# A change to a kernel

A Trainium2 kernel in raw Bass. Each change is traced through the code before it is run; then its result is given, and at the end why.

## The inputs

From the reference program:

~~~python
kernel_name = 'mk_vit_tower_postln_d1_tok_img256_r4_00addf'
~~~

The reference program's inputs, by name, type and shape:

~~~text
x: float32 [4, 64, 128, 64]
L0_tok_W: float32 [64, 1152]
L0_attn_Wq: float32 [64, 64]
L0_attn_bq: float32 [64]
L0_attn_Wk: float32 [64, 64]
L0_attn_bk: float32 [64]
L0_attn_Wv: float32 [64, 64]
L0_attn_bv: float32 [64]
L0_attn_Wo: float32 [64, 64]
L0_attn_bo: float32 [64]
L0_ffn_sW1: float32 [64, 64]
L0_ffn_sb1: float32 [64]
L0_ffn_sW2: float32 [64, 128]
L0_ffn_sb2: float32 [128]
L0_ffn_sW3: float32 [128, 64]
L0_ffn_sb3: float32 [64]
L0_ffn_eW1: float32 [4, 64, 128]
L0_ffn_eb1: float32 [4, 128]
L0_ffn_eW2: float32 [4, 128, 64]
L0_ffn_eb2: float32 [4, 64]
L0_ffn_eW3: float32 [4, 64, 64]
L0_ffn_eb3: float32 [4, 64]
L0_ffn_gW: float32 [64, 4]
L0_ffn_gb: float32 [4]
~~~

## The kernel

This version passes the check below. Parts that the changes do not touch are left out, as marked.

~~~python
from contextlib import ExitStack
import concourse.bass as bass
from concourse import mybir
F32 = mybir.dt.float32
BF16 = mybir.dt.bfloat16
ALU = mybir.AluOpType
ACT = mybir.ActivationFunctionType
AX = mybir.AxisListType
B, C, T, V = 4, 64, 128, 64
PATCH, STRIDE, NPATCH = 16, 8, 16
RF = PATCH + 2
CG = 4
N = V * NPATCH
D, H, DH = 64, 4, 16
NT = N // 128
HALF = N // 2
E = 4
SCALE = float(DH) ** -0.5
CLIP = 10000.0
EPS = 1e-5
TERMS_Q = (0, 1, 2, 0, 1, 0)
TERMS_K = (2, 1, 0, 1, 0, 0)
RUNS = ((0, 3), (3, 5), (5, 6))
KS = 16 * len(TERMS_Q)
KM = KS + 3
KW = 96
# ... lines 27 to 32 left out
    PACK[_name] = (_rows, _at, _cols)
    _at += _cols
PACK_COLS = _at
TOKEN_COLS = PACK["wqk"][1]
STAGES = H * NT
T23_AT, TURN_OUTPUT_AT, OUTPUT_AT, R1T_AT, VAR1_AT, NORM1_AT, H1T_AT = 3, 4, 5, 6, 7, 8, 9
TOKENS_AT = {7: (0, 4), 8: (4, 8)}
CLIP_AT, QK_AT, LOGITS_AT, V_AT = 9, 10, 11, 12
SHARE_AT, RANK_AT, CHOOSE_AT, GATES_AT = 12, 13, 14, 15
WEIGH_AT = {19: 0, 25: 1}
LAST_AT, R2T_AT, T01_AT, VAR2_AT, NORM2_AT = 26, 27, 28, 29, 30
FFN_STEPS = [("s1", 0), ("s1", 1)] + [(k, ch) for ch in range(2) for k in ("e0", "e1", "e2", "e3", "s2", "p0", "p1")]
STEP_STAGES = (10, 10, 11, 12, 13, 14, 15, 16, 17, 18, 19, 20, 21, 22, 23, 24)
FFN_AT = {_s: [k for k, at in zip(FFN_STEPS, STEP_STAGES) if at == _s] for _s in range(STAGES)}
assert FFN_AT[LOGITS_AT]
AHEAD1 = 8
def _head_tiles(who, h):
    return [(who, "sm", h, m, c) for m in range(NT) for c in range(2)]
_n0, _n1 = _head_tiles("n", 0), _head_tiles("n", 1)[:AHEAD1]
NEXT_MAX = _n0[2:] + _n1[:2] + [("n", "t", 0)] + _n1[2:]
# ... lines 53 to 56 left out
FIRST_MAX = _n0[:2] + NEXT_MAX
COUNTS = (3, 3, 2, 2, 2, 2, 2, 2, 2, 2, 2, 2, 2, 2, 2, 2, 2, 2, 2, 2, 2, 2, 3, 2, 3, 2, 2, 2, 2, 2, 2, 2)
BESIDE = {}
for _s in range(STAGES):
    BESIDE[_s], _line = _line[:COUNTS[_s]], _line[COUNTS[_s]:]
assert not _line
SM_SEQ, R_SEQ = [], []
for _s in range(STAGES):
    SM_SEQ += BESIDE[_s] + ([("n", "qk", 0), ("n", "qk", 1)] if _s == QK_AT else [])
    R_SEQ += [("a", "st", _s, c) for c in range(2)] + [("p", *k) for k in FFN_AT.get(_s, ())]
    R_SEQ += [("p", "l3")] if _s == LAST_AT else []
_of_stage = (("p", "t23", T23_AT), ("p", "aot", TURN_OUTPUT_AT), ("p", "wo", OUTPUT_AT), ("p", "r1t", R1T_AT),
             ("p", "h1t", H1T_AT), ("p", "gt", GATES_AT), ("p", "r2t", R2T_AT), ("p", "gl", LOGITS_AT),
             ("n", "tok", min(TOKENS_AT)), ("n", "v", V_AT), ("a", "t01", T01_AT))
M_SEQ = [e[:2] for e in sorted(_of_stage, key=lambda e: e[2])]
PROLOGUE = {"sm": [("n", "qk", 0), ("n", "qk", 1)] + FIRST_MAX, "r": [], "m": [("n", "tok"), ("n", "v")]}
SEQ = {"sm": SM_SEQ, "r": R_SEQ, "m": M_SEQ}
assert len(SM_SEQ) % 2 == 0 and len(R_SEQ) % 3 == 0
class Turn:
    def __init__(self, p, a, n, kind):
        self.p, self.a, self.n, self.kind = p, a, n, kind
        have = [k for k, v in (("p", p), ("a", a), ("n", n)) if v is not None]
        self.seq = PROLOGUE if kind == "prologue" else {r: [e for e in q if e[0] in have] for r, q in SEQ.items()}
        self.start = {}
        for r, q in SEQ.items():
# ... lines 82 to 85 left out
            self.start[r] = {"prologue": 0, "first": first, "loop": second, "last": last, "epilogue": after}[kind]
    def bank(self, ring, key, banks):
        return (self.start[ring] + self.seq[ring].index(key)) % banks
    def uses(self, ring, key=None):
        n = self.start[ring] + (self.seq[ring].index(key) if key else 0)
        return n + len(SEQ[ring]) * self.p if self.kind == "loop" else n
def run_turns(engine, turn):
    turn(Turn(None, 0, 1, "first"))
    with engine.Fori(0, B - 2) as b:
        turn(Turn(b, b + 1, b + 2, "loop"))
    turn(Turn(B - 2, B - 1, None, "last"))
    turn(Turn(B - 1, None, None, "epilogue"))
PROLOGUE_TURN = Turn(None, None, 0, "prologue")
DVE_STEPS = 32
NPT = 4
def vit_layer(nc, x, pack, out):
    with ExitStack() as ctx:
        def sb(name, shape, dt=F32):
            return ctx.enter_context(nc.sbuf_tensor(name, shape, dt))
        def sem(name):
            return ctx.enter_context(nc.semaphore(name))
        banks = [ctx.enter_context(nc.psum_tensor(f"bank{i}", [128, 512], F32)) for i in range(8)]
        sm_bank, r_bank, ot_bank, m_bank = banks[0:2], banks[2:5], banks[5:7], banks[7]
        m_bf = m_bank[:, :].bitcast(BF16)
        qk_dram = nc.dram_tensor("qk_dram", (2, 3 * DH, H * N), BF16)
        mx_dram = nc.dram_tensor("mx_dram", (H, NT, 3, 128), BF16)
        gate_dram = nc.dram_tensor("gate_dram", (E, N), F32)
        pk = sb("pk", [128, PACK_COLS])
        def w(name, r0=0, r1=None):
            rows, at, cols = PACK[name]
            return pk[r0:rows if r1 is None else r1, at:at + cols]
        ident = w("ident")
        ident_bf = sb("ident_bf", [128, 128], BF16)
        mt = sb("mt", [64, CG * 16 * PATCH])
        wtok = sb("wtok", [128, 8, 64])
        xs = sb("xs", [128, NPATCH + 1, 4 * V])
        raw = sb("raw", [128, N])
        vst = sb("vst", [128, NT, D])
        comb = sb("comb", [128, N])
        hc = sb("hc", [KW, N])
        vv = sb("vv", [128, NT, H, 32])
# ... lines 127 to 135 left out
        osb = sb("osb", [128, H, 256])
# ... lines 137 to 167 left out
        token_packed = sem("token_packed")
        packed, x_in, stack01_in, stack23_in, mrow_out, mrow_in = (
            sem(n) for n in ("packed", "x_in", "stack01_in", "stack23_in", "mrow_out", "mrow_in"))
        parts_out, gate_out, gate_in, y_out = (sem(n) for n in ("parts_out", "gate_out", "gate_in", "y_out"))
        ones_set, ident_set, mt_full, mt_read, wt_full, wt_read, pool_set = (
            sem(n) for n in ("ones_set", "ident_set", "mt_full", "mt_read", "wt_full", "wt_read", "pool_set"))
        sm_full, sm_free, r_full, r_free, m_full = (sem(n) for n in ("sm_full", "sm_free", "r_full", "r_free", "m_full"))
        res_done, p1_done, rest_done, p2_done, p3_done = (
            sem(n) for n in ("res_done", "p1_done", "rest_done", "p2_done", "p3_done"))
        raw_done, hc_done, pv_done, osb_done, ao_done = (
            sem(n) for n in ("raw_done", "hc_done", "pv_done", "osb_done", "ao_done"))
        max_done, mpart_done, comb_done, r1_done = (sem(n) for n in ("max_done", "mpart_done", "comb_done", "r1_done"))
        xc_done, sq_done, var_done, rstd_done, h1_done, h1t_done, y_done = (
            sem(n) for n in ("xc_done", "sq_done", "var_done", "rstd_done", "h1_done", "h1t_done", "y_done"))
        logits_done, val_done, vv_done = (sem(n) for n in ("logits_done", "val_done", "vv_done"))
        gl_done, gd_done, ge_done, gu_done, gw_done, gwt_done, e2g_done = (
            sem(n) for n in ("gl_done", "gd_done", "ge_done", "gu_done", "gw_done", "gwt_done", "e2g_done"))
        dve_step = sem("dve_step")
        block = ctx.enter_context(nc.Block())
        x_v = x.rearrange("b c (n g j) v -> b g c n (j v)", n=NPATCH, g=2, j=4)
        x_last = x[:, :, T - 1, :]
        out_v = out.rearrange("b (v g i) o -> b g v (i o)", v=V, g=2, i=NT)
        @block.sync
        def _(sp):
            def load_x(b):
                for g in range(2):
                    sp.dma_start(xs[64 * g:64 * g + 64, 0:NPATCH, :], x_v[b, g]).then_inc(x_in, 16)
                    for j in range(4):
                        sp.dma_start(xs[64 * g:64 * g + 64, NPATCH, V * j:V * j + V], x_last[b]).then_inc(x_in, 16)
            def parts_to_dram(b, first=False):
                if not first:
                    sp.wait_ge(stack23_in, 96 * b)
                for part, done in enumerate((p1_done, p2_done, p3_done)):
                    sp.wait_ge(done, 2 * b + 2)
                    for side in range(2):
                        place = (2 - part if side else part) * DH
                        sp.dma_start(qk_dram[side, place:place + DH, :].rearrange("d (h n) -> (d h) n", h=H),
                                     parts[64 * side:64 * side + 64, part, :]).then_inc(parts_out, 16)
            def stacks(b, h0):
                sp.wait_ge(parts_out, 96 * (b + 1))
                for side, dst in enumerate((qst, kst)):
                    for t0, t1 in RUNS:
                        r0 = DH * (2 - TERMS_K[t0] if side else TERMS_Q[t0])
                        arrived = stack23_in if h0 else stack01_in
                        sp.dma_start(dst[DH * t0:DH * t1, h0:h0 + 2, :].rearrange("p h n -> p (h n)"),
                                     qk_dram[side, r0:r0 + DH * (t1 - t0), N * h0:N * h0 + 2 * N]).then_inc(arrived, 16)
            def max_rows(b, h):
                sp.wait_ge(mpart_done, H * b + h + 1)
                sp.dma_start(mx_dram[h], mpart[:, h % 2, :, :]).then_inc(mrow_out, 16)
                sp.wait_ge(mrow_out, 16 * (H * b + h + 1))
                sp.dma_start(qst[KS:KM, h, :].rearrange("p (j n) -> p j n", j=NT),
                             mx_dram[h].rearrange("j t n -> t j n")).then_inc(mrow_in, 16)
            def gates(b):
                sp.wait_ge(gwt_done, b + 1)
                sp.dma_start(gate_dram.ap().rearrange("e (i n) -> (e i) n", i=NT), gwt[:, :]).then_inc(gate_out, 16)
                sp.wait_ge(gate_out, 16 * (b + 1))
                for e in range(E):
                    sp.dma_start(wgb[64 * (e % 2):64 * (e % 2) + 64, e // 2, :],
                                 gate_dram[e:e + 1, :].to_broadcast([64, N])).then_inc(gate_in, 16)
                sp.dma_start(h1t[KW:KW + E, :], gate_dram.ap()).then_inc(gate_in, 16)
            def store(b):
                sp.wait_ge(y_done, b + 1)
                for g in range(2):
                    sp.dma_start(out_v[b, g], y[64 * g:64 * g + 64, :, :].rearrange("p i o -> p (i o)")).then_inc(y_out, 16)
            def turn(t):
                p, a, n = t.p, t.a, t.n
                if p is not None and a is not None:
                    sp.wait_ge(r_full, t.uses("r"))
                    stacks(a, 2)
                if n is not None:
                    sp.wait_ge(raw_done, 2 * a + 2)
                    load_x(n)
                if a is not None:
# ... lines 241 to 266 left out
        def _(pool):
            for n, (dst, value) in enumerate((
                    (hc[64:KW, :], 0.0), (h1t[64:KW, :], 0.0), (s1o[64:KW, :, :], 0.0),
                    (hc[64:65, :], 1.0), (h1t[64:65, :], 1.0), (s1o[64:65, :, :], 1.0), (vv[:, :, :, 16:32], 1.0),
                    (kst[KS:KM, :, :], 1.0), (halfpow[:, :], -0.5))):
                if n:
                    pool.wait_ge(pool_set, n)
                pool.memset(dst, value).then_inc(pool_set, 1)
            pool.wait_ge(pool_set, 9)
            pool.memset(zero[:, :], 0.0).then_inc(rstd_done, 1)
            pool.wait_ge(rstd_done, 1)
            def third_parts(b, first=False):
                if not first:
                    pool.wait_ge(res_done, b)
                for c in range(2):
                    s = slice(c * HALF, (c + 1) * HALF)
                    pool.wait_ge(p2_done, 2 * b + c + 1)
                    pool.tensor_tensor(parts[:, 2, s], rest[:, s], parts[:, 1, s], ALU.subtract).then_inc(p3_done, 1)
            def rstd(n):
                pool.wait_ge(var_done, n + 1)
                pool.tensor_tensor(st[:, 4, :], st[:, 3, :], halfpow[:, :], ALU.pow).then_inc(rstd_done, 1)
            def turn(t):
                p, a, n = t.p, t.a, t.n
                if a is not None:
                    if p is not None:
                        pool.wait_ge(rstd_done, 2 * p + 1)
                        pool.wait_ge(pv_done, H * NT * a)
                    pool.wait_ge(val_done, a + 1)
                    kept = vst[:, :, :].rearrange("p i (h d) -> p (i h) d", d=DH)
                    pool.tensor_tensor(vv[:, :, :, 0:DH].rearrange("p i h d -> p (i h) d"), kept,
                                       zero[:, :].unsqueeze(2).to_broadcast([128, NT * H, DH]),
                                       ALU.subtract).then_inc(vv_done, 1)
                    if p is not None:
                        pool.wait_ge(m_full, t.uses("m", ("p", "wo")) + 1)
                    pool.wait_ge(raw_done, 2 * a + 2)
                    pool.wait_ge(vv_done, a + 1)
                    pool.tensor_tensor(comb[64:128, :], raw[64:128, :], zero[64:128, 0:1].to_broadcast([64, N]),
                                       ALU.subtract).then_inc(res_done, 1)
                if p is not None:
                    if a is not None:
                        pool.wait_ge(res_done, a + 1)
                    rstd(2 * p)
                if n is not None:
                    if p is not None:
                        pool.wait_ge(rstd_done, 2 * p + 2)
                    third_parts(n)
                if p is not None:
                    pool.wait_ge(rstd_done, 2 * p + 2)
                    if n is not None:
                        pool.wait_ge(p3_done, 2 * n + 2)
                    rstd(2 * p + 1)
            third_parts(0, first=True)
            run_turns(pool, turn)
        @block.tensor
        def _(pe):
            def sm_slot(t, key):
                pe.wait_ge(sm_free, t.uses("sm", key) + 1)
                return sm_bank[t.bank("sm", key, 2)]
            def r_slot(t, key):
                pe.wait_ge(r_free, t.uses("r", key) + 1)
                return r_bank[t.bank("r", key, 3)]
            m_read = {"t01": (ao_done, 4, 2), "t23": (ao_done, 4, 4), "aot": (comb_done, 2, 2), "wo": (r1_done, 1, 1),
                      "r1t": (xc_done, 2, 1), "h1t": (h1t_done, 2, 2), "gl": (gl_done, 1, 1), "gt": (gwt_done, 1, 1),
                      "r2t": (xc_done, 2, 2), "tok": (raw_done, 2, 2), "v": (val_done, 1, 1)}
            def m_slot(t, key):
                at = t.seq["m"].index(key)
                if at:
                    who, name = t.seq["m"][at - 1]
                    x = {"p": t.p, "a": t.a, "n": t.n}[who]
                elif t.kind == "prologue":
                    return
                elif t.kind == "first":
                    name, x = "v", 0
                else:
                    name, x = "t01", t.p
                done, per, offset = m_read[name]
                pe.wait_ge(done, per * x + offset)
            def setup():
                pe.wait_ge(token_packed, 16)
                for g in range(16):
                    mm = pe.matmul(ot_bank[g // 8][0:64, 64 * (g % 8):64 * (g % 8) + 64],
                                   w("wt")[:, 64 * g:64 * g + 64], w("dft"), start=True, stop=True)
                mm.then_inc(mt_full, 1)
                pe.wait_ge(mt_read, 4)
                for kt in range(8):
                    mm = pe.transpose(m_bank[:, 64 * kt:64 * kt + 64], mt[:, 128 * kt:128 * kt + 128], ident[0:64, 0:64])
                mm.then_inc(wt_full, 1)
                pe.wait_ge(wt_read, 1)
                pe.wait_ge(ident_set, 1)
                pe.wait_ge(pool_set, 9)
            def tokens(t, k0=0, k1=8):
                if k0 == 0:
                    m_slot(t, ("n", "tok"))
                    pe.wait_ge(x_in, 160 * (t.n + 1))
                for kt in range(k0, k1):
                    for nn in range(2):
                        n0 = 8 * nn + kt // 4
                        mm = pe.matmul(m_bank[64 * nn:64 * nn + 64, :], wtok[:, kt, :],
                                       xs[:, n0:n0 + 8, V * (kt % 4):V * (kt % 4) + V],
                                       start=(kt == 0), stop=(kt == 7))
                if k1 == 8:
                    mm.then_inc(m_full, 1)
            def project_qk(t):
                pe.wait_ge(hc_done, 2 * t.n + 2)
                for c in range(2):
                    bank = sm_slot(t, ("n", "qk", c))
                    pe.matmul(bank[:, :], w("wqk"), hc[:, c * HALF:(c + 1) * HALF],
                              start=True, stop=True).then_inc(sm_full, 1)
            def project_v(t):
                m_slot(t, ("n", "v"))
                for i in range(NT):
                    mm = pe.matmul(m_bank[:, D * i:D * i + D], hc[:, 128 * i:128 * i + 128], w("wv"), start=True, stop=True)
                mm.then_inc(m_full, 1)
            def maxima(t, keys):
                for key in keys:
                    if key not in t.seq["sm"]:
                        continue
                    x = t.n if key[0] == "n" else t.a
                    bank = sm_slot(t, key)
                    if key[1] == "t":
                        pe.wait_ge(max_done, H * x + key[2] + 1)
                        pe.transpose(bank[0:NT, 0:128], ngm[:, key[2], :], ident).then_inc(sm_full, 1)
                        continue
                    h, m, c = key[2:]
                    if (h, m, c) == (0, 0, 0):
                        pe.wait_ge(stack01_in, 96 * (x + 1))
                    if (h, m, c) == (2, 0, 0):
                        pe.wait_ge(stack23_in, 96 * (x + 1))
                    pe.matmul(bank[:, :], qst[0:KS, h, 128 * m:128 * m + 128], kst[0:KS, h, c * HALF:(c + 1) * HALF],
                              start=True, stop=True).then_inc(sm_full, 1)
            def scores(t, s):
                h, m = s // NT, s % NT
                if m == 0:
                    pe.wait_ge(mrow_in, 16 * (H * t.a + h + 1))
                for c in range(2):
                    bank = r_slot(t, ("a", "st", s, c))
                    pe.matmul(bank[:, :], kst[0:KM, h, 128 * m:128 * m + 128], qst[0:KM, h, c * HALF:(c + 1) * HALF],
                              start=True, stop=True).then_inc(r_full, 1)
            def weigh(t, b, h, m):
                if b is t.p:
                    pe.wait_ge(r_free, t.uses("r") - 2 * (NT - 1 - m) + 3)
                else:
                    pe.wait_ge(r_free, t.uses("r", ("a", "st", NT * h + m, 1)) + 4)
                if m == 0:
                    if t.p is not None or h >= 2:
                        pe.wait_ge(osb_done, H * b + h - 1)
                    if h == 0:
                        pe.wait_ge(vv_done, b + 1)
                for j in range(4):
                    mm = pe.matmul(ot_bank[h % 2][32 * j:32 * j + 32, 0:256], vv[:, m, h, :],
                                   pt[:, m % NPT, 256 * j:256 * j + 256], start=(m == 0), stop=(m == NT - 1),
                                   tile_position=(0, 32 * j))
                mm.then_inc(pv_done, 1)
            def turn_heads(t, who, pair):
                b = t.p if who == "p" else t.a
                m_slot(t, (who, ("t01", "t23")[pair]))
                pe.wait_ge(osb_done, H * b + 2 * pair + 2)
                for n in range(4):
                    mm = pe.transpose(m_bank[:, 128 * n:128 * n + 128],
                                      osb[:, 2 * pair + n // 2, 128 * (n % 2):128 * (n % 2) + 128], ident)
                mm.then_inc(m_full, 1)
            def turn_output(t):
                m_slot(t, ("p", "aot"))
                pe.wait_ge(ao_done, 4 * t.p + 4)
                for i in range(NT // 2):
                    mm = pe.transpose(m_bf[:, 128 * i:128 * i + 128],
                                      ao[:, 2 * i:2 * i + 2, :].rearrange("p a o -> p (a o)"), ident_bf[:, :])
                mm.then_inc(m_full, 1)
            def output(t):
                m_slot(t, ("p", "wo"))
                pe.wait_ge(res_done, t.p + 1)
                for c in range(2):
                    mm = pe.matmul(m_bank[64 * c:64 * c + 64, :], w("wo"), comb[:, c * HALF:(c + 1) * HALF],
                                   start=True, stop=True)
                mm.then_inc(m_full, 1)
            def turn_residual(t, name, src):
                m_slot(t, ("p", name))
                if name == "r1t":
                    pe.wait_ge(r1_done, t.p + 1)
                else:
                    pe.wait_ge(r_free, t.uses("r", ("p", "l3")) + 4)
                for c in range(4):
                    mm = pe.transpose(m_bank[:, 128 * c:128 * c + 128], src[:, 128 * c:128 * c + 128], ident)
                mm.then_inc(m_full, 1)
            def turn_h1(t):
                m_slot(t, ("p", "h1t"))
                pe.wait_ge(h1_done, t.p + 1)
                for c in range(4):
                    mm = pe.transpose(m_bank[:, 128 * c:128 * c + 128],
                                      h1[:, 2 * c:2 * c + 2, :].rearrange("p a o -> p (a o)"), ident)
                mm.then_inc(m_full, 1)
            def turn_logits(t):
                for i in range(NT):
                    mm = pe.transpose(m_bank[:, E * i:E * i + E], logits[:, 128 * i:128 * i + 128], ident[0:E, 0:E])
                mm.then_inc(m_full, 1)
            def turn_gates(t):
                m_slot(t, ("p", "gt"))
                pe.wait_ge(gw_done, t.p + 1)
                pe.transpose(m_bank[0:E * NT, 0:128], gw[:, :, :].rearrange("p e i -> p (e i)"), ident).then_inc(m_full, 1)
            def ffn_step(t, kind, ch):
# ... lines 467 to 479 left out
                else:
                    for k in range(2):
                        e = 2 * int(kind[1]) + k
                        mm = pe.matmul(bank[64 * k:64 * k + 64, :], w("e2")[:, 64 * e:64 * e + 64], e1o[:, ch, e, :],
                                       start=True, stop=True)
                mm.then_inc(r_full, 1)
            def last_layer(t):
                bank = r_slot(t, ("p", "l3"))
                pe.wait_ge(gate_in, 80 * (t.p + 1))
                pe.wait_ge(r_free, t.uses("r", ("p", "s2", 1)) + 4)
                for k in range(4):
                    if k == 2:
                        pe.wait_ge(e2g_done, 4 * t.p + 4)
                    for ch in range(2):
                        lhs = (w("w3"), w("s3"), w("e3")[:, 0:64], w("e3")[:, 64:128])[k]
                        rhs = (h1t[:, ch * HALF:(ch + 1) * HALF], s2o[:, ch, :], e2g[:, ch, 0, :], e2g[:, ch, 1, :])[k]
                        mm = pe.matmul(bank[64 * ch:64 * ch + 64, :], lhs, rhs, start=(k == 0), stop=(k == 3))
                mm.then_inc(r_full, 1)
            def of_p(t, s):
                if s == T23_AT:
                    turn_heads(t, "p", 1)
                if s == TURN_OUTPUT_AT:
                    turn_output(t)
                if s == OUTPUT_AT:
                    output(t)
                if s == R1T_AT:
                    turn_residual(t, "r1t", r1)
                if s == H1T_AT:
                    turn_h1(t)
                if s == GATES_AT:
                    turn_gates(t)
                if s == R2T_AT:
                    turn_residual(t, "r2t", r2)
            def turn(t):
                for s in range(STAGES):
# ... lines 515 to 525 left out
                        if s == LOGITS_AT:
                            turn_logits(t)
                        if s == LAST_AT:
                            last_layer(t)
                    maxima(t, BESIDE[s][1:2])
                    if t.n is not None:
                        if s in TOKENS_AT:
                            tokens(t, *TOKENS_AT[s])
                        if s == V_AT:
                            project_v(t)
                    if s % NT == 1 and s > NT:
                        weigh(t, t.a, s // NT - 1, NT - 2) if t.a is not None else None
                        weigh(t, t.a, s // NT - 1, NT - 1) if t.a is not None else None
                    if s == 1 and t.p is not None:
# ... lines 540 to 552 left out
            project_v(PROLOGUE_TURN)
            maxima(PROLOGUE_TURN, FIRST_MAX)
            run_turns(pe, turn)
        @block.scalar
        def _(act):
            def raw_tokens(t):
                act.wait_ge(m_full, t.uses("m", ("n", "tok")) + 1)
                if t.a is not None:
                    act.wait_ge(res_done, t.a + 1)
                    act.wait_ge(hc_done, 2 * t.a + 2)
                for nn in range(2):
                    dst = raw[64:128, :].rearrange("p (i g v) -> p g i v", g=2, v=V)[:, nn]
                    act.activation(dst, m_bank[64 * nn:64 * nn + 64, :].rearrange("p (i v) -> p i v", v=V),
                                   ACT.Copy).then_inc(raw_done, 1)
            def first_parts(t):
                for c in range(2):
                    act.wait_ge(sm_full, t.uses("sm", ("n", "qk", c)) + 1)
                    bank = sm_bank[t.bank("sm", ("n", "qk", c), 2)]
                    act.activation(parts[:, 0, c * HALF:(c + 1) * HALF], bank[:, :], ACT.Copy).then_inc(p1_done, 1)
            def exponentials(t, s):
                for c in range(2):
                    if t.p is not None or s >= NPT:
                        act.wait_ge(pv_done, H * NT * t.a + s - NPT + 1)
                    key = ("a", "st", s, c)
                    act.wait_ge(r_full, t.uses("r", key) + 1)
                    act.activation(pt[:, s % NPT, c * HALF:(c + 1) * HALF], r_bank[t.bank("r", key, 3)][:, :], ACT.Exp,
                                   scale=SCALE).then_inc(r_free, 1)
            def turned_output(t):
                act.wait_ge(m_full, t.uses("m", ("p", "aot")) + 1)
                for k in range(2):
                    act.activation(comb[0:64, :].rearrange("p (i k n) -> p k i n", k=2, n=128)[:, k],
                                   m_bf[64 * k:64 * k + 64, 0:HALF].rearrange("p (i n) -> p i n", n=128),
                                   ACT.Copy).then_inc(comb_done, 1)
            def projected(t):
                act.wait_ge(m_full, t.uses("m", ("p", "wo")) + 1)
                act.activation(r1[:, :], m_bank[:, :], ACT.Identity, bias=w("bo")).then_inc(r1_done, 1)
            def squares(n):
                act.wait_ge(xc_done, n + 1)
                act.activation(sq[:, :, :], xc[:, :, :], ACT.Square).then_inc(sq_done, 1)
            def turned_h1(t):
                act.wait_ge(m_full, t.uses("m", ("p", "h1t")) + 1)
                for g in range(2):
                    act.activation(h1t[0:64, g * HALF:(g + 1) * HALF], m_bank[64 * g:64 * g + 64, :],
                                   ACT.Copy).then_inc(h1t_done, 1)
            def ffn_step(t, kind, ch):
                key = ("p", kind, ch)
                act.wait_ge(r_full, t.uses("r", key) + 1)
                bank = r_bank[t.bank("r", key, 3)]
                if kind == "s1":
                    dst, src, bias = s1o[0:64, ch, :], bank[0:64, :], 0.0
                    act.activation(logits[:, ch * HALF:(ch + 1) * HALF], bank[64:64 + E, :],
                                   ACT.Copy).then_inc(logits_done, 1)
                elif kind[0] == "e":
                    dst, src, bias = e1o[:, ch, int(kind[1]), :], bank[:, :], 0.0
                elif kind == "s2":
                    dst, src, bias = s2o[:, ch, :], bank[:, :], 0.0
                else:
                    k = int(kind[1])
                    dst, src, bias = e2o[:, ch, k, :], bank[:, :], w("eb2")[:, k:k + 1]
                act.activation(dst, src, ACT.Relu, bias=bias).then_inc(r_free, 1)
            def of_p(t, s):
                p = t.p
                for kind, ch in FFN_AT.get(s, ()):
                    ffn_step(t, kind, ch)
                if s == TURN_OUTPUT_AT:
                    turned_output(t)
                if s == OUTPUT_AT:
                    projected(t)
                if s == R1T_AT:
                    squares(2 * p)
                if s == H1T_AT:
                    turned_h1(t)
                if s == LOGITS_AT:
                    act.wait_ge(gd_done, 2 * p + 1)
                    act.activation(ge[:, :, :], gd[:, :, :], ACT.Exp).then_inc(ge_done, 1)
                if s == SHARE_AT:
                    act.wait_ge(gd_done, 2 * p + 2)
                    act.activation(gu[:, :, :], gd[:, :, :], ACT.Exp).then_inc(gu_done, 1)
                if s == GATES_AT:
                    act.wait_ge(m_full, t.uses("m", ("p", "gt")) + 1)
                    act.activation(gwt[:, :], m_bank[0:E * NT, 0:128], ACT.Copy).then_inc(gwt_done, 1)
                if s == LAST_AT:
                    key = ("p", "l3")
                    act.wait_ge(r_full, t.uses("r", key) + 1)
                    act.activation(r2[:, :], r_bank[t.bank("r", key, 3)][:, :], ACT.Copy).then_inc(r_free, 1)
                if s == R2T_AT:
                    squares(2 * p + 1)
            def turn(t):
                for s in range(STAGES):
                    if t.a is not None:
                        exponentials(t, s)
                    if t.p is not None:
                        of_p(t, s)
                    if t.n is not None:
                        if s == max(TOKENS_AT):
                            raw_tokens(t)
                        if s == QK_AT:
                            first_parts(t)
            act.wait_ge(packed, 16)
            raw_tokens(PROLOGUE_TURN)
            first_parts(PROLOGUE_TURN)
            run_turns(act, turn)
        @block.vector
        def _(dve):
            taken = [0, 0, 0]
            def step(ins):
                taken[1] += 1
                ins.then_inc(dve_step, 1)
                dve.wait_ge(dve_step, DVE_STEPS * taken[2] + (taken[0] + taken[1]))
            def setup():
                dve.memset(later[:, :, 0:1], 3.0).then_inc(sm_free, 2)
                dve.memset(later[:, :, 1:2], 2.0).then_inc(r_free, 3)
                dve.memset(later[:, :, 2:3], 1.0).then_inc(y_out, 1)
                step(dve.memset(later[:, :, 3:4], 0.0))
                dve.wait_ge(token_packed, 16)
                dve.tensor_copy(ident_bf[:, :], ident).then_inc(ident_set, 1)
                dve.wait_ge(mt_full, 1)
                for k in range(2):
                    src = ot_bank[k][0:64, :].rearrange("o (c k g j) -> o k j g c", k=2, g=2, j=4)
                    dst = mt[:, :].rearrange("o (k j g c) -> o k j g c", k=2, j=4, g=2)
                    for half in range(2):
                        dve.tensor_copy(dst[:, half, :, :, 32 * k:32 * k + 32], src[:, half]).then_inc(mt_read, 1)
                dve.wait_ge(wt_full, 1)
                dve.tensor_copy(wtok[:, :, :].rearrange("p k o -> p (k o)"), m_bank[:, :]).then_inc(wt_read, 1)
                dve.wait_ge(pool_set, 9)
            def clip(t):
                dve.wait_ge(raw_done, 2 * t.n + 2)
                for c in range(2):
                    s = slice(c * HALF, (c + 1) * HALF)
                    dve.tensor_scalar(hc[0:64, s], raw[64:128, s], CLIP, -CLIP, ALU.min, ALU.max).then_inc(hc_done, 1)
            def rest_of(t, c):
                s = slice(c * HALF, (c + 1) * HALF)
                key = ("n", "qk", c)
                dve.wait_ge(p1_done, 2 * t.n + c + 1)
                dve.tensor_tensor(rest[:, s], sm_bank[t.bank("sm", key, 2)][:, :], parts[:, 0, s],
                                  ALU.subtract).then_inc(sm_free, 1)
                dve.wait_ge(sm_free, t.uses("sm", key) + 3)
                dve.tensor_copy(parts[:, 1, s], rest[:, s]).then_inc(p2_done, 1)
            def values(t):
                dve.wait_ge(m_full, t.uses("m", ("n", "v")) + 1)
                dve.tensor_copy(vst[:, :, :].rearrange("p i d -> p (i d)"), m_bank[:, :]).then_inc(val_done, 1)
            def max_tile(t, key):
                h, m, c = key[2:]
                dve.wait_ge(sm_full, t.uses("sm", key) + 1)
                dve.tensor_reduce(mx2[:, h, m, c:c + 1], sm_bank[t.bank("sm", key, 2)][:, :], AX.X, ALU.max).then_inc(sm_free, 1)
                if (m, c) == (NT - 1, 1):
                    dve.wait_ge(sm_free, t.uses("sm", key) + 3)
                    dve.tensor_reduce(ngm[:, h, :], mx2[:, h, :, :], AX.X, ALU.max, negate=True).then_inc(max_done, 1)
            def split_max(t, key):
                h = key[2]
                bank = sm_bank[t.bank("sm", key, 2)][0:NT, 0:128]
                dve.wait_ge(sm_full, t.uses("sm", key) + 1)
                step(dve.tensor_copy(mpart[:, h % 2, 0, :], bank))
                dve.tensor_tensor(mrest[:, :], bank, mpart[:, h % 2, 0, :], ALU.subtract).then_inc(sm_free, 1)
                dve.wait_ge(sm_free, t.uses("sm", key) + 3)
                step(dve.tensor_copy(mpart[:, h % 2, 1, :], mrest[:, :]))
                dve.tensor_tensor(mpart[:, h % 2, 2, :], mrest[:, :], mpart[:, h % 2, 1, :],
                                  ALU.subtract).then_inc(mpart_done, 1)
            def maxima(t, keys):
                for key in keys:
                    if key in t.seq["sm"]:
                        (split_max if key[1] == "t" else max_tile)(t, key)
            def head_out(b, h):
                dve.wait_ge(pv_done, H * NT * b + NT * (h + 1))
                dve.tensor_copy(osb[:, h, :], ot_bank[h % 2][:, 0:256]).then_inc(osb_done, 1)
            def divide(t, who, p):
                b = t.p if who == "p" else t.a
                dve.wait_ge(m_full, t.uses("m", (who, ("t01", "t23")[p])) + 1)
                turned = m_bank[:, :].rearrange("p (k a j d) -> p k a j d", k=2, a=2, j=4)
                step(dve.reciprocal(rec[:, p, :, :].rearrange("p k n -> p (k n)"),
                                       m_bank[:, :].rearrange("p (n d) -> p n d", d=32)[:, :, DH]))
                for k in range(2):
                    h = 2 * p + k
                    dst = ao[:, :, DH * h:DH * h + DH].rearrange("p (j a) d -> p a j d", a=2)
                    dve.tensor_tensor(dst, turned[:, k, :, :, 0:DH],
                                      rec[:, p, k, :].rearrange("p (a j) -> p a j", a=2).unsqueeze(3)
                                      .to_broadcast([128, 2, 4, DH]), ALU.mult).then_inc(ao_done, 1)
            def spread(v):
                return v.unsqueeze(2).to_broadcast([128, NT, D])
            def centre(t, name):
                dve.wait_ge(m_full, t.uses("m", ("p", name)) + 1)
                r = m_bank[:, :].rearrange("p (g o) -> p g o", o=D)
                step(dve.tensor_reduce(st[:, 0, :], r, AX.X, ALU.add))
                dve.scalar_tensor_tensor(out=xc[:, :, :], in0=spread(st[:, 0, :]), scalar=-1.0 / D, in1=r,
                                         op0=ALU.mult, op1=ALU.add).then_inc(xc_done, 1)
            def variance(n):
                dve.wait_ge(sq_done, n + 1)
                step(dve.tensor_reduce(st[:, 2, :], sq[:, :, :], AX.X, ALU.add))
                dve.tensor_scalar(st[:, 3, :], st[:, 2, :], 1.0 / D, EPS, ALU.mult, ALU.add).then_inc(var_done, 1)
            def first_norm(b):
                dve.wait_ge(rstd_done, 2 * b + 2)
                dve.tensor_tensor(h1[:, :, :], xc[:, :, :], spread(st[:, 4, :]), ALU.mult).then_inc(h1_done, 1)
            def second_norm(b):
                dve.wait_ge(rstd_done, 2 * b + 3)
                dve.wait_ge(y_out, 32 * b + 1)
                dve.tensor_tensor(y[:, :, :].rearrange("p (a c) o -> p c a o", a=2),
                                  xc[:, :, :].rearrange("p (c a) o -> p c a o", a=2),
                                  st[:, 4, :].rearrange("p (c a) -> p c a", a=2).unsqueeze(3)
                                  .to_broadcast([128, 4, 2, D]), ALU.mult).then_inc(y_done, 1)
            def over(v):
                return v.unsqueeze(2).to_broadcast([128, NT, E])
            def less_maximum(t):
                b = t.p
                dve.wait_ge(m_full, t.uses("m", ("p", "gl")) + 1)
                dve.tensor_copy(gl[:, :, :].rearrange("p i e -> p (i e)"), m_bank[:, 0:NT * E]).then_inc(gl_done, 1)
                dve.wait_ge(gl_done, b + 1)
                step(dve.tensor_reduce(gs[:, 0, :], gl[:, :, :], AX.X, ALU.max))
                dve.tensor_tensor(gd[:, :, :], gl[:, :, :], over(gs[:, 0, :]), ALU.subtract).then_inc(gd_done, 1)
            def shares(b):
                dve.wait_ge(ge_done, b + 1)
                step(dve.tensor_reduce(gs[:, 1, :], ge[:, :, :], AX.X, ALU.add))
                step(dve.reciprocal(gs[:, 2, :], gs[:, 1, :]))
                step(dve.tensor_tensor(gp[:, :, :], ge[:, :, :], over(gs[:, 2, :]), ALU.mult))
                step(dve.tensor_reduce(gs[:, 3, :], gp[:, :, :], AX.X, ALU.max))
                dve.tensor_tensor(gd[:, :, :], gp[:, :, :], over(gs[:, 3, :]), ALU.subtract).then_inc(gd_done, 1)
# ... lines 768 to 787 left out
            def weigh_experts(t, ch):
# ... lines 789 to 791 left out
                for k in range(2):
                    dve.wait_ge(r_free, t.uses("r", ("p", f"p{k}", ch)) + 4)
                    dve.tensor_tensor(e2g[:, ch, k, :], e2o[:, ch, k, :], wgb[:, k, ch * HALF:(ch + 1) * HALF],
                                      ALU.mult).then_inc(e2g_done, 1)
            def of_p(t, s):
                p = t.p
                if s == 2:
                    head_out(p, H - 1)
                if s == T23_AT:
                    divide(t, "p", 1)
                if s == R1T_AT:
                    centre(t, "r1t")
                if s == VAR1_AT:
                    variance(2 * p)
                if s == NORM1_AT:
                    first_norm(p)
                if s == LOGITS_AT:
                    less_maximum(t)
                if s == SHARE_AT:
                    shares(p)
                if s == RANK_AT:
                    rank_gates()
                if s == CHOOSE_AT:
                    choose(p)
                if s in WEIGH_AT:
                    weigh_experts(t, WEIGH_AT[s])
                if s == R2T_AT:
                    centre(t, "r2t")
                if s == VAR2_AT:
                    variance(2 * p + 1)
                if s == NORM2_AT:
                    second_norm(p)
            def turn(t):
                taken[:] = taken[0] + taken[1], 0, (t.p if t.kind == "loop" else 0)
                if t.kind == "last":
                    taken[0] += DVE_STEPS * (B - 3)
                for s in range(STAGES):
                    if t.p is not None:
                        of_p(t, s)
                    if t.n is not None and s == CLIP_AT:
                        clip(t)
                    maxima(t, BESIDE[s])
                    if s % NT == 2 and s > NT and t.a is not None:
                        head_out(t.a, s // NT - 1)
                    if t.n is not None:
                        if s == QK_AT:
                            rest_of(t, 0)
                            rest_of(t, 1)
                        if s == V_AT:
                            values(t)
                    if s == T01_AT and t.a is not None:
# ... lines 843 to 854 left out
    def put(name, value, r0=0, c0=0):
        value = np.asarray(value)
        at = PACK[name][1]
        pack[r0:r0 + value.shape[0], at + c0:at + c0 + value.shape[1]] = value
# ... lines 859 to 888 left out
    tok = a["L0_tok_W"].reshape(D, RF, C // CG, CG)
# ... lines 890 to 893 left out
def kernel(**inputs):
# ... lines 895 to 900 left out
    args = [nc.dram_tensor(n, v.shape, mybir.dt.from_np(v.dtype), kind="ExternalInput").ap() for n, v in arrays.items()]
    out = nc.dram_tensor("out", (B, N, D), F32, kind="ExternalOutput").ap()
# ... lines 903 to 906 left out
~~~

## The check

Each version is built for the chip and then run in the instruction-level simulator with its race detector on. The run must end, and the outputs must be finite and agree with the reference within bounds. A version can fail by a data race, a semaphore race, a deadlock, NaN or inf, wrong values, a read of memory that it has not written, or a refusal by the build. The simulator fills memory that was never written with NaN and refuses most reads of bytes that still belong to an earlier tile.

## Change 1, to the kernel above

~~~diff
--- before.py
+++ after.py
@@ -36,7 +36,7 @@
 TOKEN_COLS = PACK["wqk"][1]
 STAGES = H * NT
 T23_AT, TURN_OUTPUT_AT, OUTPUT_AT, R1T_AT, VAR1_AT, NORM1_AT, H1T_AT = 3, 4, 5, 6, 7, 8, 9
-TOKENS_AT = {7: (0, 4), 8: (4, 8)}
+TOKEN_STAGES = (5, 5, 6, 6, 7, 7, 8, 8)
 CLIP_AT, QK_AT, LOGITS_AT, V_AT = 9, 10, 11, 12
 SHARE_AT, RANK_AT, CHOOSE_AT, GATES_AT = 12, 13, 14, 15
 WEIGH_AT = {19: 0, 25: 1}
@@ -67,9 +67,9 @@
     R_SEQ += [("p", "l3")] if _s == LAST_AT else []
 _of_stage = (("p", "t23", T23_AT), ("p", "aot", TURN_OUTPUT_AT), ("p", "wo", OUTPUT_AT), ("p", "r1t", R1T_AT),
              ("p", "h1t", H1T_AT), ("p", "gt", GATES_AT), ("p", "r2t", R2T_AT), ("p", "gl", LOGITS_AT),
-             ("n", "tok", min(TOKENS_AT)), ("n", "v", V_AT), ("a", "t01", T01_AT))
+             ("a", "t01", T01_AT))
 M_SEQ = [e[:2] for e in sorted(_of_stage, key=lambda e: e[2])]
-PROLOGUE = {"sm": [("n", "qk", 0), ("n", "qk", 1)] + FIRST_MAX, "r": [], "m": [("n", "tok"), ("n", "v")]}
+PROLOGUE = {"sm": [("n", "qk", 0), ("n", "qk", 1)] + FIRST_MAX, "r": [], "m": []}
 SEQ = {"sm": SM_SEQ, "r": R_SEQ, "m": M_SEQ}
 assert len(SM_SEQ) % 2 == 0 and len(R_SEQ) % 3 == 0
 class Turn:
@@ -105,7 +105,7 @@
         def sem(name):
             return ctx.enter_context(nc.semaphore(name))
         banks = [ctx.enter_context(nc.psum_tensor(f"bank{i}", [128, 512], F32)) for i in range(8)]
-        sm_bank, r_bank, ot_bank, m_bank = banks[0:2], banks[2:5], banks[5:7], banks[7]
+        sm_bank, r_bank, ot_bank, token_bank, m_bank = banks[0:2], banks[2:5], banks[5], banks[6], banks[7]
         m_bf = m_bank[:, :].bitcast(BF16)
         qk_dram = nc.dram_tensor("qk_dram", (2, 3 * DH, H * N), BF16)
         mx_dram = nc.dram_tensor("mx_dram", (H, NT, 3, 128), BF16)
@@ -179,6 +179,7 @@
         max_done, mpart_done, comb_done, r1_done = (sem(n) for n in ("max_done", "mpart_done", "comb_done", "r1_done"))
         xc_done, sq_done, var_done, rstd_done, h1_done, h1t_done, y_done = (
             sem(n) for n in ("xc_done", "sq_done", "var_done", "rstd_done", "h1_done", "h1t_done", "y_done"))
+        token_full = sem("token_full")
         logits_done, val_done, vv_done = (sem(n) for n in ("logits_done", "val_done", "vv_done"))
         gl_done, gd_done, ge_done, gu_done, gw_done, gwt_done, e2g_done = (
             sem(n) for n in ("gl_done", "gd_done", "ge_done", "gu_done", "gw_done", "gwt_done", "e2g_done"))
@@ -187,13 +188,17 @@
         x_v = x.rearrange("b c (n g j) v -> b g c n (j v)", n=NPATCH, g=2, j=4)
         x_last = x[:, :, T - 1, :]
         out_v = out.rearrange("b (v g i) o -> b g v (i o)", v=V, g=2, i=NT)
+        def token_weight_halves(k, half):
+            src = (ot_bank, token_bank)[k][0:64, :].rearrange("o (c k g j) -> o k j g c", k=2, g=2, j=4)
+            dst = mt[:, :].rearrange("o (k j g c) -> o k j g c", k=2, j=4, g=2)
+            return dst[:, half, :, :, 32 * k:32 * k + 32], src[:, half]
         @block.sync
         def _(sp):
             def load_x(b):
                 for g in range(2):
                     sp.dma_start(xs[64 * g:64 * g + 64, 0:NPATCH, :], x_v[b, g]).then_inc(x_in, 16)
-                    for j in range(4):
-                        sp.dma_start(xs[64 * g:64 * g + 64, NPATCH, V * j:V * j + V], x_last[b]).then_inc(x_in, 16)
+                    sp.dma_start(xs[64 * g:64 * g + 64, NPATCH, :].rearrange("p (j v) -> p j v", j=4),
+                                 x_last[b].unsqueeze(1).to_broadcast([64, 4, V])).then_inc(x_in, 16)
             def parts_to_dram(b, first=False):
                 if not first:
                     sp.wait_ge(stack23_in, 96 * b)
@@ -327,16 +332,14 @@
                 return r_bank[t.bank("r", key, 3)]
             m_read = {"t01": (ao_done, 4, 2), "t23": (ao_done, 4, 4), "aot": (comb_done, 2, 2), "wo": (r1_done, 1, 1),
                       "r1t": (xc_done, 2, 1), "h1t": (h1t_done, 2, 2), "gl": (gl_done, 1, 1), "gt": (gwt_done, 1, 1),
-                      "r2t": (xc_done, 2, 2), "tok": (raw_done, 2, 2), "v": (val_done, 1, 1)}
+                      "r2t": (xc_done, 2, 2)}
             def m_slot(t, key):
                 at = t.seq["m"].index(key)
                 if at:
                     who, name = t.seq["m"][at - 1]
                     x = {"p": t.p, "a": t.a, "n": t.n}[who]
-                elif t.kind == "prologue":
+                elif t.kind == "first":
                     return
-                elif t.kind == "first":
-                    name, x = "v", 0
                 else:
                     name, x = "t01", t.p
                 done, per, offset = m_read[name]
@@ -344,7 +347,7 @@
             def setup():
                 pe.wait_ge(token_packed, 16)
                 for g in range(16):
-                    mm = pe.matmul(ot_bank[g // 8][0:64, 64 * (g % 8):64 * (g % 8) + 64],
+                    mm = pe.matmul((ot_bank, token_bank)[g // 8][0:64, 64 * (g % 8):64 * (g % 8) + 64],
                                    w("wt")[:, 64 * g:64 * g + 64], w("dft"), start=True, stop=True)
                 mm.then_inc(mt_full, 1)
                 pe.wait_ge(mt_read, 4)
@@ -356,16 +359,17 @@
                 pe.wait_ge(pool_set, 9)
             def tokens(t, k0=0, k1=8):
                 if k0 == 0:
-                    m_slot(t, ("n", "tok"))
-                    pe.wait_ge(x_in, 160 * (t.n + 1))
+                    if t.a is not None:
+                        pe.wait_ge(val_done, t.n)
+                    pe.wait_ge(x_in, 64 * (t.n + 1))
                 for kt in range(k0, k1):
                     for nn in range(2):
                         n0 = 8 * nn + kt // 4
-                        mm = pe.matmul(m_bank[64 * nn:64 * nn + 64, :], wtok[:, kt, :],
+                        mm = pe.matmul(token_bank[64 * nn:64 * nn + 64, :], wtok[:, kt, :],
                                        xs[:, n0:n0 + 8, V * (kt % 4):V * (kt % 4) + V],
                                        start=(kt == 0), stop=(kt == 7))
                 if k1 == 8:
-                    mm.then_inc(m_full, 1)
+                    mm.then_inc(token_full, 1)
             def project_qk(t):
                 pe.wait_ge(hc_done, 2 * t.n + 2)
                 for c in range(2):
@@ -373,10 +377,11 @@
                     pe.matmul(bank[:, :], w("wqk"), hc[:, c * HALF:(c + 1) * HALF],
                               start=True, stop=True).then_inc(sm_full, 1)
             def project_v(t):
-                m_slot(t, ("n", "v"))
+                pe.wait_ge(raw_done, 2 * t.n + 2)
                 for i in range(NT):
-                    mm = pe.matmul(m_bank[:, D * i:D * i + D], hc[:, 128 * i:128 * i + 128], w("wv"), start=True, stop=True)
-                mm.then_inc(m_full, 1)
+                    mm = pe.matmul(token_bank[:, D * i:D * i + D], hc[:, 128 * i:128 * i + 128], w("wv"),
+                                   start=True, stop=True)
+                mm.then_inc(token_full, 1)
             def maxima(t, keys):
                 for key in keys:
                     if key not in t.seq["sm"]:
@@ -408,12 +413,12 @@
                 else:
                     pe.wait_ge(r_free, t.uses("r", ("a", "st", NT * h + m, 1)) + 4)
                 if m == 0:
-                    if t.p is not None or h >= 2:
-                        pe.wait_ge(osb_done, H * b + h - 1)
+                    if t.p is not None or h > 0:
+                        pe.wait_ge(osb_done, H * b + h)
                     if h == 0:
                         pe.wait_ge(vv_done, b + 1)
                 for j in range(4):
-                    mm = pe.matmul(ot_bank[h % 2][32 * j:32 * j + 32, 0:256], vv[:, m, h, :],
+                    mm = pe.matmul(ot_bank[32 * j:32 * j + 32, 0:256], vv[:, m, h, :],
                                    pt[:, m % NPT, 256 * j:256 * j + 256], start=(m == 0), stop=(m == NT - 1),
                                    tile_position=(0, 32 * j))
                 mm.then_inc(pv_done, 1)
@@ -529,8 +534,8 @@
                             last_layer(t)
                     maxima(t, BESIDE[s][1:2])
                     if t.n is not None:
-                        if s in TOKENS_AT:
-                            tokens(t, *TOKENS_AT[s])
+                        if s in TOKEN_STAGES:
+                            tokens(t, TOKEN_STAGES.index(s), TOKEN_STAGES.index(s) + TOKEN_STAGES.count(s))
                         if s == V_AT:
                             project_v(t)
                     if s % NT == 1 and s > NT:
@@ -556,13 +561,13 @@
         @block.scalar
         def _(act):
             def raw_tokens(t):
-                act.wait_ge(m_full, t.uses("m", ("n", "tok")) + 1)
+                act.wait_ge(token_full, 2 * t.n + 1)
                 if t.a is not None:
                     act.wait_ge(res_done, t.a + 1)
                     act.wait_ge(hc_done, 2 * t.a + 2)
                 for nn in range(2):
                     dst = raw[64:128, :].rearrange("p (i g v) -> p g i v", g=2, v=V)[:, nn]
-                    act.activation(dst, m_bank[64 * nn:64 * nn + 64, :].rearrange("p (i v) -> p i v", v=V),
+                    act.activation(dst, token_bank[64 * nn:64 * nn + 64, :].rearrange("p (i v) -> p i v", v=V),
                                    ACT.Copy).then_inc(raw_done, 1)
             def first_parts(t):
                 for c in range(2):
@@ -644,10 +649,16 @@
                     if t.p is not None:
                         of_p(t, s)
                     if t.n is not None:
-                        if s == max(TOKENS_AT):
+                        if s == TOKEN_STAGES[-1]:
                             raw_tokens(t)
                         if s == QK_AT:
                             first_parts(t)
+            act.wait_ge(token_packed, 16)
+            act.activation(ident_bf[:, :], ident, ACT.Copy).then_inc(ident_set, 1)
+            act.wait_ge(mt_full, 1)
+            for half in range(2):
+                dst, src = token_weight_halves(1, half)
+                act.activation(dst, src, ACT.Copy).then_inc(mt_read, 1)
             act.wait_ge(packed, 16)
             raw_tokens(PROLOGUE_TURN)
             first_parts(PROLOGUE_TURN)
@@ -664,14 +675,10 @@
                 dve.memset(later[:, :, 1:2], 2.0).then_inc(r_free, 3)
                 dve.memset(later[:, :, 2:3], 1.0).then_inc(y_out, 1)
                 step(dve.memset(later[:, :, 3:4], 0.0))
-                dve.wait_ge(token_packed, 16)
-                dve.tensor_copy(ident_bf[:, :], ident).then_inc(ident_set, 1)
                 dve.wait_ge(mt_full, 1)
-                for k in range(2):
-                    src = ot_bank[k][0:64, :].rearrange("o (c k g j) -> o k j g c", k=2, g=2, j=4)
-                    dst = mt[:, :].rearrange("o (k j g c) -> o k j g c", k=2, j=4, g=2)
-                    for half in range(2):
-                        dve.tensor_copy(dst[:, half, :, :, 32 * k:32 * k + 32], src[:, half]).then_inc(mt_read, 1)
+                for half in range(2):
+                    dst, src = token_weight_halves(0, half)
+                    dve.tensor_copy(dst, src).then_inc(mt_read, 1)
                 dve.wait_ge(wt_full, 1)
                 dve.tensor_copy(wtok[:, :, :].rearrange("p k o -> p (k o)"), m_bank[:, :]).then_inc(wt_read, 1)
                 dve.wait_ge(pool_set, 9)
@@ -689,8 +696,8 @@
                 dve.wait_ge(sm_free, t.uses("sm", key) + 3)
                 dve.tensor_copy(parts[:, 1, s], rest[:, s]).then_inc(p2_done, 1)
             def values(t):
-                dve.wait_ge(m_full, t.uses("m", ("n", "v")) + 1)
-                dve.tensor_copy(vst[:, :, :].rearrange("p i d -> p (i d)"), m_bank[:, :]).then_inc(val_done, 1)
+                dve.wait_ge(token_full, 2 * t.n + 2)
+                dve.tensor_copy(vst[:, :, :].rearrange("p i d -> p (i d)"), token_bank[:, :]).then_inc(val_done, 1)
             def max_tile(t, key):
                 h, m, c = key[2:]
                 dve.wait_ge(sm_full, t.uses("sm", key) + 1)
@@ -714,7 +721,7 @@
                         (split_max if key[1] == "t" else max_tile)(t, key)
             def head_out(b, h):
                 dve.wait_ge(pv_done, H * NT * b + NT * (h + 1))
-                dve.tensor_copy(osb[:, h, :], ot_bank[h % 2][:, 0:256]).then_inc(osb_done, 1)
+                dve.tensor_copy(osb[:, h, :], ot_bank[:, 0:256]).then_inc(osb_done, 1)
             def divide(t, who, p):
                 b = t.p if who == "p" else t.a
                 dve.wait_ge(m_full, t.uses("m", (who, ("t01", "t23")[p])) + 1)
@@ -830,9 +837,9 @@
                         of_p(t, s)
                     if t.n is not None and s == CLIP_AT:
                         clip(t)
-                    maxima(t, BESIDE[s])
                     if s % NT == 2 and s > NT and t.a is not None:
                         head_out(t.a, s // NT - 1)
+                    maxima(t, BESIDE[s])
                     if t.n is not None:
                         if s == QK_AT:
                             rest_of(t, 0)
~~~

### Trace

1. Hunks in order.
 - Constants: `TOKENS_AT` becomes `TOKEN_STAGES = (5, 5, 6, 6, 7, 7, 8, 8)`.
 - Sequences: `tok` and `v` leave `M_SEQ`; the prologue's `m` list is empty.
 - Banks: `ot_bank` is `banks[5]`, `token_bank` is `banks[6]`, `m_bank` stays `banks[7]`.
 - New semaphore `token_full`; new helper `token_weight_halves`.
 - `load_x`: four repeated-row DMAs per `g` become one broadcast DMA.
 - PE: `m_read`, `m_slot`, setup banks, `tokens`, `project_v`, `weigh`, stage dispatch.
 - ACT: `raw_tokens` waits on `token_full`; setup gains `ident_bf` and half of the `mt` copies.
 - DVE: setup shrinks, `values` and `head_out` change banks, `head_out` moves before `maxima`.

2. `load_x`. Does 64 per batch match? Each `g` issues two DMAs of 16, so 2 * 2 * 16 = 64, and `pe.wait_ge(x_in, 64 * (t.n + 1))` asks for 64, 128, and 256 for n=3. The destination `[64, 256]` is viewed as `[64, 4, 64]`; the source `x_last[b]` is `[64, 64]`, unsqueezed and broadcast to `[64, 4, 64]`. The four copies of row T-1 land at V*j as before. Only the source repeats, which the Trainium skill's DMA page allows. `load_x(n)` still waits `raw_done >= 2a+2`, which follows the matmuls that read `xs` for a. The count matches, provided the prologue's load, in left-out lines, calls this function.

3. Setup. PE writes g=0..7 into `ot_bank` and 8..15 into `token_bank`, then `mt_full`. The Trainium skill's TensorE page says matmuls complete in order, so the last one's increment covers all 16. DVE takes k=0 and ACT k=1, in separate PSUM banks. Source: 512 = c*16, c=32, giving `[64, 4, 2, 32]` per half; destination is `mt` with strides 128, 64, 1 at offset 32k. The element mapping equals the removed loop's. The two engines' destinations interleave in 32-column runs without sharing an element. `mt_read` collects 2+2=4 and PE waits for 4, the full total, so the order of the increments does not matter. ACT reads PSUM and writes fp32 SBUF, legal; partition plus three free dims fits a 4-D operand.

4. `ident_bf` is now written by ACT after `token_packed`, with `ident_set` attached; PE waits `ident_set >= 1` before any turn. The dropped DVE `token_packed` wait is covered by `mt_full`, which follows PE's own wait on it. `dve_step` is not touched, since the removed copies were not `step` calls. ACT waiting on `mt_full` before `packed` holds nothing that PE setup needs first.

5. `token_bank`, batch 0. PE has waited `mt_read >= 4`, so ACT's setup read is over. Tokens raise `token_full` to 1; ACT waits `2*0+1`; `raw_done` reaches 2; `project_v` waits 2 and raises `token_full` to 2; `values` waits 2 and makes `val_done` 1. Batch 1 (first turn): `tokens` at stage 5 waits `val_done >= 1`; counts 3 and 4. Batch 3 (last loop trip, b=1): waits `val_done >= 3`; counts 7 and 8. Each reader finishes before the next writer. Partial sums span stages 5 to 8; slices are (0,2), (2,4), (4,6), (6,8), with start at kt 0 and stop at kt 7. The two `nn` groups occupy different quadrants and nothing else writes the bank in between.

6. Does `project_v` lose its `hc` ordering? `project_qk` waits `hc_done >= 2n+2` at stage 10, before stage 12 on the same queue. In the prologue the neighbouring lines are left out. Does `values` overwrite `vst` while Pool reads it for a? Pool's `vv_done` precedes its `res_done`; `raw_tokens(n)` waits `res_done >= a+1`; `project_v` waits `raw_done`; `values` waits `token_full`. That chain closes it. `clip` overwriting `hc` after `project_v` of the previous batch is ordered by DVE's own earlier `values` wait.

7. `m` ring after removal: t23, aot, wo, r1t, h1t, gl, gt, r2t, t01.
 - First turn has only t01, `m_slot` returns; the last user was the weight transpose, read by DVE under `wt_read`, on which PE waited.
 - Loop: t23 waits `ao_done >= 4p+2`. h1t now waits `xc_done >= 2p+1`, and `centre` reads `m_bank` last in the instruction that increments it. gt waits `gl_done >= p+1`, and t01 waits `xc_done >= 2p+2`.
 - `turn_logits` has no slot wait of its own; its printed predecessor is still h1t, and any waits in the left-out `turn` and `ffn_step` lines are not altered.
 - Last and epilogue start with t23 too.
 - Counts: `uses` takes `len(SEQ["m"])`=9 per trip; prologue length 0. The start formulas are in the partly left-out `__init__`.

8. One `ot_bank`. Head h's first matmul waits `osb_done >= H*b + h`. b=0: h=0 none, h=1 needs 1, h=2 needs 2, h=3 needs 3; `head_out(0, h-1)` supplies exactly those. b=1: h=0 needs 4, from `head_out(p, 3)`. So the start that overwrites the bank follows DVE's read. The unguarded first head in the first turn follows setup's `mt_read` wait. No bank conflict.

9. Can the stronger wait close a cycle? Head 0's m=6 and 7 are issued at PE stage 9. DVE at stage 10 runs `head_out` before `maxima(BESIDE[10])`, needing `pv_done` = 8. PE's stage-9 maxima need only slots freed by DVE's earlier keys: key i needs i-2. So PE reaches `weigh(7)`, which needs `exp(7)`; that ACT step needs `pv_done >= 4`. DVE then raises `osb_done`, and PE continues at stage 10. With a third stage-10 key, PE waits for DVE's key 0, which sits after `head_out`, itself waiting only on stage 9. Stages 18 and 26 have the same shape. At stage 2, `head_out(p, 3)` runs in `of_p` before maxima and waits for p's last products; the line issuing those at PE stage 1 is left out, but its branch is printed.

10. Does DVE reach stage 10 at all? Stage 9's `clip` waits `raw_done` from ACT stage 8, which needs PE stage 8 tokens and Pool's `res_done >= a+1`. Pool needs `m_full` for `wo` (PE stage 5), `val_done` and `vv_done` from earlier. None waits on the new `osb_done` values at stage 10. Tokens at stage 5 wait on `val_done` from the previous turn and on a load gated by `raw_done` of a and by SP's preceding stacks, both already met by earlier work.

11. Moving `head_out` ahead of `maxima`: it writes `osb[:, h]`. Head 0's old contents were read by t01 in the previous turn, on whose `m_full` DVE's `divide` waited; head 2's by t23 at stage 3. The swap touches no maxima buffer.

12. No failure follows from the printed lines. The riskiest new access is the start of each head in the single `ot_bank`, closed by `pe.wait_ge(osb_done, H * b + h)`; the next is the two-engine fill of `mt`, closed by `pe.wait_ge(mt_read, 4)`. Remaining doubt lies in left-out lines of the setup, prologue and ring starts. The forecast is a pass.

Verdict before the run: it passes the check (chance of passing: 85 in 100).

### Result

The version passed the check.

## Why change 1 passed

A near version failed with a data race:

~~~text
PsumBankConflict: PSUM bank conflict (core 0): DVE READ(bank5) and the earlier PE WRITE(bank5) both use PSUM bank 5, partitions 0-31, and nothing orders them: the earlier instruction is PE instruction #170 and engine DVE is only synchronized with PE instructions through #169.
Prior Instruction I-678 :  PE Matmult wait:S[r_free]>=21 out=[dt.float32@bank5_set+256:[[512, 32], [1, 256]]] in=[dt.float32@pt_set:[[4096, 128], [1, 256]], dt.float32@vv_set+32:[[1024, 128], [1, 32]]] start_tensor_calc=True stop_tensor_calc=False tile_size=(128, 32) tile_position=(0, 0) 
[cut]
~~~

From that version to this one (the hunks that bear on the fault; 4 others are left out):

~~~diff
--- before.py
+++ after.py
@@ -410,10 +414,10 @@
                     pe.wait_ge(r_free, t.uses("r", ("a", "st", NT * h + m, 1)) + 4)
                 if m == 0:
-                    if t.p is not None or h >= 2:
-                        pe.wait_ge(osb_done, H * b + h - 1)
+                    if t.p is not None or h > 0:
+                        pe.wait_ge(osb_done, H * b + h)
                     if h == 0:
                         pe.wait_ge(vv_done, b + 1)
                 for j in range(4):
-                    mm = pe.matmul(ot_bank[32 * j:32 * j + 32, 256 * (h % 2):256 * (h % 2) + 256], vv[:, m, h, :],
+                    mm = pe.matmul(ot_bank[32 * j:32 * j + 32, 0:256], vv[:, m, h, :],
                                    pt[:, m % NPT, 256 * j:256 * j + 256], start=(m == 0), stop=(m == NT - 1),
                                    tile_position=(0, 32 * j))
@@ -716,5 +722,5 @@
             def head_out(b, h):
                 dve.wait_ge(pv_done, H * NT * b + NT * (h + 1))
-                dve.tensor_copy(osb[:, h, :], ot_bank[:, 256 * (h % 2):256 * (h % 2) + 256]).then_inc(osb_done, 1)
+                dve.tensor_copy(osb[:, h, :], ot_bank[:, 0:256]).then_inc(osb_done, 1)
             def divide(t, who, p):
                 b = t.p if who == "p" else t.a
@@ -832,7 +838,7 @@
                     if t.n is not None and s == CLIP_AT:
                         clip(t)
-                    maxima(t, BESIDE[s])
                     if s % NT == 2 and s > NT and t.a is not None:
                         head_out(t.a, s // NT - 1)
+                    maxima(t, BESIDE[s])
                     if t.n is not None:
                         if s == QK_AT:
~~~

The delicate place is the single `ot_bank`, which holds all four heads in turn. `head_out` reads it on DVE while PE moves on to the next head. The deciding line is `pe.wait_ge(osb_done, H * b + h)` under `if t.p is not None or h > 0`. In the first turn, heads 1, 2 and 3 wait for 1, 2 and 3, so the previous head's copy is complete.

The near version split bank 5 by columns, `256 * (h % 2)`, and waited `osb_done >= H * b + h - 1` only when `t.p is not None or h >= 2`. Its I-678 writes `bank5_set+256` from `vv_set+32` with start set and waits `r_free>=21`. For head 1, m=0 in the first turn, `("a", "st", 8, 1)` has index 17, and 17 + 4 = 21. That matmul had no `osb_done` wait. The DVE read is likely `head_out(0, 0)`, whose `pv_done` wait covers head 0 only. The message cuts off its instruction.

Disjoint columns do not help. The rule, in both the message and the Trainium skill's PSUM page, is that two engines must be ordered per bank and 32-partition quadrant. The stronger wait makes DVE's copy gate PE, and `head_out` now stands before `maxima`. Keeping the old order with this wait was not run.

On a chip. No chip run of this version is shown, and a pass in the simulator leaves that open.

The trace in hindsight. The forecast was right. Step 8 decided it: `osb_done` targets 1, 2, 3 for batch 0 and 4 for head 0 of batch 1 all recount. Also recounted: `x_in` 2 * 2 * 16 = 64, `mt_read` 2 + 2 = 4, `token_full` 7 and 8 for batch 3, nine `m` entries, and `pv_done` 4 before the exponential of stage 7. Step 9 rests partly on left-out lines of PE's `turn`, which place each head's first `weigh` within its stage. Steps 6 and 7 leave the prologue neighbours and ring starts open in the same way. The pass settles those doubts for the simulator: no deadlock, and counts that meet. Step 11 checks the `head_out` swap for buffers only; its bearing on progress is in step 9.

To carry over. When two PSUM buffers are folded into one bank, check that every engine pair is ordered per bank and 32-partition quadrant, including the first trips that a guard such as `h >= 2` exempts. Then check that the added wait cannot block the reader that must satisfy it.
